# A change to a kernel

A Trainium2 kernel in raw Bass. Each change is traced through the code before it is run; then its result is given, and at the end why.

## The inputs

From the reference program:

~~~python
kernel_name = 'mk_adj_resnorm_d4_adj_64_e7ca5b'
~~~

The reference program's inputs, by name, type and shape:

~~~text
x: float32 [8192, 64]
adj: float32 [8192, 8192]
L0_gnn_t: float32 [1]
L0_gnn_B: float32 [64, 64]
L0_gnn_W1: float32 [65, 256]
L0_gnn_b1: float32 [256]
L0_gnn_W2: float32 [256, 64]
L0_gnn_b2: float32 [64]
L1_gnn_weights: float32 [4, 64, 64]
L1_gnn_bias: float32 [64]
L2_gnn_W: float32 [128, 64]
L2_gnn_b: float32 [64]
L3_gnn_weight: float32 [64, 64]
L3_gnn_bias: float32 [64]
~~~

## The kernel

This version passes the check below. Parts that the changes do not touch are left out, as marked.

~~~python
import math
from collections import namedtuple
import concourse.bass as bass
from concourse import mybir
from concourse.alu_op_type import AluOpType as ALU
Pair = namedtuple("Pair", "c k r kind I J pr opens closes first_of_block")
def block_of(k, r, NB):
    return NB - 1 - r if k % 2 else r
def sweep_groups(k, NB):
    blocks = [block_of(k, r, NB) for r in range(NB)]
    out = []
    if k == 1:
        for r in range(NB):
            single, older = ("S", r, blocks[r:]), ("P", r, blocks[:r])
# ... lines 15 to 17 left out
        order = "D2 D1 D0 D3 D4 P1 D5 P2 D6 P3 D7 P4 P5 P6 P7"
    else:
        order = "D2 D1 D0 D3 D4 P1 D5 P2 P3 D6 P4 D7 P5 P6 P7"
    for name in order.split():
        r = int(name[1:])
# ... lines 23 to 29 stand in the diff
    P = 128
    D = x_cols.shape[0]
    N = x_cols.shape[1]
    BLK = 1024
    NB = N // BLK
    G = N // P
    Q = BLK // P
    NP = 4
    NR = 6
    NH = 3
    NW = 4
    HALF = 512
    HID = w1.shape[1]
# ... lines 43 to 50 left out
    def place(name, shape, dt, at_byte=None):
        size = 2 if dt == bf16 else 4
        for n in shape[1:]:
            size *= n
        off = (at_off[0] + 31) // 32 * 32 if at_byte is None else at_byte
        if at_byte is None:
            at_off[0] = off + size
        return nc.alloc_sbuf_tensor_at(name, shape, dt, offset=off), off
    T, T_at = place("T", [P, G, 2, 2, D], f32r)
    SV, SV_at = place("SV", [P, N], f32)
    O, _ = place("O", [P, G, D], f32)
    raw, raw_at = place("raw", [P, NR, 2, BLK], f32)
    lo, _ = place("lo", [P, NR, 2, BLK], f32r, raw_at)
    hi, _ = place("hi", [P, NH, 2, BLK], f32r)
# ... lines 65 to 79 stand in the diff
    hb_sb, _ = place("hb_sb", [P, 3, HC], f32)
    eye, _ = place("eye", [P, P], f32)
    pick1, _ = place("pick1", [P, D + 1], f32)
    comb2, _ = place("comb2", [P, 2 * D], f32)
# ... lines 84 to 93 stand in the diff
    RD, _ = place("RD", [P, G], f32)
    st1, _ = place("st1", [P, Q], f32)
    st2, _ = place("st2", [P, Q], f32)
    st3, _ = place("st3", [P, Q], f32)
    w_bias, _ = place("w_bias", [P, 1], f32)
    spare, _ = place("spare", [P, 1], f32)
    S, _ = place("S", [P, G, 2 * D], f32r, SV_at)
    block_bytes = Q * 4 * D * 4
    M, _ = place("M", [P, Q, BLK], bf16, T_at + 6 * block_bytes)
    Wf, _ = place("Wf", [P, NW, BLK], f32r, T_at + 4 * block_bytes)
    assert at_off[0] <= nc.sbuf_usable_end, (at_off, nc.sbuf_usable_end)
    sem = nc.alloc_semaphore
    raw_in = [sem(f"raw_in{s}") for s in range(NR)]
    hi_done, lo_done = sem("hi_done"), sem("lo_done")
    hi_used, pair_done = sem("hi_used"), sem("pair_done")
    sv_act, sv_dve = sem("sv_act"), sem("sv_dve")
    ut_act, ut_dve = sem("ut_act"), sem("ut_dve")
    comb_done, psf_free = sem("comb_done"), sem("psf_free")
    h_done, tanh_done = sem("h_done"), sem("tanh_done")
    x_done, tp_done, tt_done, w_done = sem("x_done"), sem("tp_done"), sem("tt_done"), sem("w_done")
    xo_done, tpx_done, tx_done = sem("xo_done"), sem("tpx_done"), sem("tx_done")
    var_ready, sd_ready = sem("var_ready"), sem("sd_ready")
# ... lines 116 to 122 stand in the diff
    pool_ready, const_ready = sem("pool_ready"), sem("const_ready")
    half = [sem(f"half{h}") for h in range(2)]
    rank_done, wt_done, weigh_done = sem("rank_done"), sem("wt_done"), sem("weigh_done")
    ot_done, rows_done, rows_used = sem("ot_done"), sem("rows_done"), sem("rows_used")
    out_ready, out_all = sem("out_ready"), sem("out_all")
    ACC = [nc.alloc_psum_tensor(f"ACC{a}", [P, BLK], f32) for a in range(2)]
    PSF = nc.alloc_psum_tensor("PSF", [P, Q, P], f32)
    PST = nc.alloc_psum_tensor("PST", [P, BLK], f32)[:]
    PSF_flat = PSF[:].rearrange("p q n -> p (q n)")
    def ph(slot):
        return slice(D * slot, D * slot + D)
    def u_slot(k):
        return (k - 1) % 2
    def cols(I):
        return slice(I * BLK, (I + 1) * BLK)
    def gs(I):
        return slice(I * Q, (I + 1) * Q)
    pairs, acc_of, group_end, row_end, group_order = [], {}, {}, {}, []
# ... lines 141 to 151 stand in the diff
                                      J == blocks[0] and pr == 0, J == blocks[-1] and pr == NP - 1, pr == 0))
            group_order.append((k, kind, r))
            group_end[k, kind, r] = row_end[k, r] = pairs[-1].c
    n_pairs = len(pairs)
    last_use = {(p.k, p.J): p.c for p in pairs}
    n_all = n_pairs + NB * NB * NP
    n_chunks = NB * G
    last_acc = acc_of[group_order[-1]]
    row_no = {}
    for k, kind, r in group_order:
        if group_end[k, kind, r] == row_end[k, r]:
            row_no[k, r] = len(row_no)
    v_count = {(k, block_of(k, r, NB)): n + 1 for (k, r), n in row_no.items()}
    at_c = {name: {} for name in ("PE", "DVE", "ACT")}
# ... lines 166 to 171 stand in the diff
        c = row_end[1, r] - 16
        due("PE", c, "hid0", 1, r)
        due("ACT", c + 3, "tanh0", 1, r)
        due("PE", c + 3, "hid1", 1, r)
        due("ACT", c + 6, "tanh1", 1, r)
    for k, kind, r in group_order:
        c = group_end[k, kind, r]
        if k > 1 and kind == "D":
            due("ACT", c - NP + (2 if r == 0 else 0), "st", k, r)
# ... lines 181 to 196 stand in the diff
            due("ACT", c + 9, "root", k, r)
            due("DVE", c + 8, "fin_b", k, r)
            due("PE", c + 10, "tp", k, r)
            due("ACT", c + 13, "tt", k, r)
            due("PE", c + 13, "w02", k, r)
            due("DVE", c + 15, "res", k, r)
        elif k < 5:
            if k == 3:
                due("DVE", c, "whole", k, r)
            if r:
                due("DVE", c + 2, "sum", k, r)
                due("ACT", c + 5, "keep", k, r)
            due("PE", c + 2, "comb", k, r)
            due("DVE", c + 5, "fin_a", k, r)
            if k == 4:
                due("ACT", c + 8, "root", k, r)
                due("DVE", c + 7, "fin_b", k, r)
        elif r < NB - 1:
            due("DVE", c - 3, "whole", k, r)
            due("PE", c - 2, "tpx", k, r)
            due("ACT", c + 1, "tx", k, r)
            if r:
                due("DVE", c + 2, "sum", k, r)
            due("PE", c + 2, "comb", k, r)
            due("DVE", c + 5, "fin_a", k, r)
            due("ACT", c + 7, "root", k, r)
            due("DVE", c + 7, "fin_b", k, r)
            due("ACT", c + 10, "root", k, r)
# ... lines 225 to 233 stand in the diff
            due("ACT", c, "tx", k, r)
            due("DVE", c + 1, "sum", k, r)
            due("PE", c + 3, "comb", k, r)
            due("DVE", c + 7, "fin_a", k, r)
            due("ACT", c + 5, "root", k, r)
            due("DVE", c + 10, "fin_b", k, r)
            due("ACT", c + 8, "root", k, r)
            due("DVE", c + 13, "fin_c", k, r)
            due("PE", c + 11, "tp", k, r)
            due("ACT", c + 12, "tt", k, r)
            due("PE", c + 13, "l3w", k, r)
            due("ACT", c + 14, "s_hi", k, r)
            due("DVE", c + 18, "s_lo", k, r)
    for I in range(NB - 1):
        c = n_pairs + (I + 1) * NP * NB - 1
        due("ACT", c + 2, "ot", 6, I)
        due("PE", c + 4, "rows", 6, I)
        due("DVE", c + 8, "out_a", 6, I)
        due("DVE", c + 9, "out_b", 6, I)
        due("DVE", c + 10, "out_c", 6, I)
        due("DVE", c + 11, "out_d", 6, I)
    def steps(engine, c):
        return at_c[engine].get(c, ())
    def numbered(engine, *names):
        count = {}
        for c in sorted(at_c[engine]):
            for step, k, r in at_c[engine][c]:
# ... lines 261 to 272 stand in the diff
    psf_got = numbered("DVE", "fin_a", "res", "s_lo")
    assert [key[1:] for key in psf_put] == [key[1:] for key in psf_got]
# ... lines 275 to 289 stand in the diff
    held_before, holder = {}, {}
# ... lines 291 to 304 stand in the diff
                    I, o = divmod(c - n_pairs, NB * NP)
                    J, pr = divmod(NB * NP - 1 - o, NP)
                s, before = c % NR, c - NR
                if 0 <= before < n_pairs:
                    sp.wait_ge(pair_done, before + 1)
                elif before >= n_pairs:
                    sp.wait_ge(half[0], 2 * (before - n_pairs) + 2)
                    sp.wait_ge(half[1], 2 * (before - n_pairs) + 2)
                sp.dma_start(raw[:, s], at[(I * NB + J) * NP + pr].rearrange(
                    "p (s i) -> p s i", s=2)).then_inc(raw_in[s], 16)
        @block.gpsimd
        def _(pool):
            for n, src in enumerate((w1_t, b1_c, t_col)):
                pool.dma_start(hb_sb[:, n, :], src).then_inc(c_hid, 16)
            for lo_p in (0, D):
                pool.dma_start(l1w_sb[lo_p:lo_p + D], l1_w).then_inc(c_rest, 16)
                pool.dma_start(l2wb[lo_p:lo_p + D], l2_w[:, D:2 * D]).then_inc(c_rest, 16)
# ... lines 322 to 335 stand in the diff
                nc.gpsimd.memset(T[:, g, 0, 1].bitcast(f32), 1.0)
                nc.gpsimd.memset(T[:, g, 1, 1].bitcast(f32), 0.0).then_inc(pool_ready, 1)
        @block.scalar
        def _(act):
            roots = [0]
            def split_hi(c):
                act.wait_ge(raw_in[c % NR], 16 * (c // NR + 1))
# ... lines 343 to 345 left out
                nc.scalar.copy(hi[:, c % NH], raw[:, c % NR]).then_inc(hi_done, 1)
            def weights(m):
# ... lines 348 to 350 left out
                nc.scalar.activation(Wf[:, m % NW, :], rank_banks[m % 2], ACT.Exp, scale=-LN2,
                                     bias=w_bias[:, 0:1]).then_inc(wt_done, 1)
# ... lines 353 to 356 left out
            def evacuate_out(I):
                act.wait_ge(weigh_done, (I + 1) * G)
                nc.scalar.copy(OT[:], out_acc[I % 2]).then_inc(ot_done, 1)
            def step(what, k, r):
                I, u, v = block_of(k, r, NB), ph(u_slot(k)), ph(1 - u_slot(k))
                if what == "diag":
                    part = v if r < NB - 1 else slice(0, P)
                    act.wait_ge(pair_done, group_end[k, "D", r] + 1)
                    nc.scalar.copy(SV[part, cols(I)], ACC[acc_of[k, "D", r]][part, :]).then_inc(sv_act, 1)
                elif what == "st":
                    act.wait_ge(v_done, v_count[k - 1, I])
                    if k == 3:
                        act.wait_ge(pair_done, d_end[d_turn[k, r] - 2] + 1)
                        src, dst = T[:, gs(I), :, u_slot(k)], ST[d_turn[k, r] % 2][:]
                    else:
# ... lines 372 to 392 stand in the diff
                    else:
                        act.wait_ge(comb_done, combs["comb", k, r])
                    nc.scalar.copy(SV[v, cols(I)], ACC[acc_of[k, "P", r]][v, :]).then_inc(sv_act, 1)
# ... lines 396 to 402 stand in the diff
                    nc.scalar.activation(hT[:, c, :], PST, ACT.Tanh, bias=hb_sb[:, 0, c:c + 1]).then_inc(
                        tanh_done, 1)
                elif what == "root":
                    root()
                elif what == "tt":
                    act.wait_ge(tp_done, tps["tp", k, r])
                    src = PSF_flat if (k, r) == (5, NB - 1) else PST
# ... lines 410 to 427 stand in the diff
                else:
                    weights(2 * (c - n_pairs))
                    weights(2 * (c - n_pairs) + 1)
                for args in steps("ACT", c):
                    step(*args)
# ... lines 433 to 435 left out
            nc.scalar.activation(RD[:], RS[:], ACT.Sqrt).then_inc(sd_ready, 1)
            for I in range(NB):
                act.wait_ge(out_ready, I + 1)
                act.dma_start(out[I], O[:, gs(I), :]).then_inc(out_all, 16)
            act.wait_ge(out_all, 16 * NB)
        @block.vector
        def _(dve):
            links, roots = [0], [0]
            tt, ts = nc.vector.tensor_tensor, nc.vector.tensor_scalar
            stt, copy = nc.vector.scalar_tensor_tensor, nc.vector.tensor_copy
            a0, a1 = ph(0), ph(1)
            def link(ins):
                links[0] += 1
                ins.then_inc(dve_chain, 1)
                dve.wait_ge(dve_chain, links[0])
            def over_feats(col):
                return col.unsqueeze(2).broadcast_to([P, Q, D])
            def over_rows(row):
                return row.unsqueeze(1).broadcast_to([P, Q, D])
            def first_operand(b):
                g = gs(block_of(1, b, NB))
                dve.wait_ge(c_x[b], 16)
                link(copy(T[:, g, 0, 0], O[:, g]))
                tt(T[:, g, 1, 0], O[:, g], T[:, g, 0, 0].bitcast(f32), ALU.subtract).then_inc(t_init, 1)
                dve.wait_ge(c_bias, 16)
                dve.wait_ge(t_init, b + 1)
# ... lines 462 to 477 stand in the diff
                nc.vector.memset(w_bias[:], -LN2 * (127 - CUT + MARK))
                ts(comb4[:], l1w_sb[:, 3, :], 2.0, None, ALU.mult).then_inc(const_ready, 1)
# ... lines 480 to 498 stand in the diff
                if m % 2 == 0:
                    dve.wait_ge(raw_in[c % NR], 16 * (c // NR + 1))
                if m >= Q - 1:
                    dve.wait_ge(rank_done, m - Q + 2)
                for h in range(2):
                    part = slice(h * HALF, (h + 1) * HALF)
                    src = raw[:, c % NR, 1 - m % 2, part]
                    if m % G == 0:
                        ins = ts(M[:, (m + 1) % Q, part], src, 0.0, None, ALU.not_equal)
                    else:
                        dve.wait_ge(half[h], m)
                        ins = stt(M[:, (m + 1) % Q, part], src, 0.0, M[:, m % Q, part], ALU.not_equal, ALU.add)
                    ins.then_inc(half[h], 1)
            def row_sums():
                link(nc.vector.tensor_reduce(st1[:], xr[:], AX, ALU.add))
            def centre():
                row_sums()
                link(stt(xr[:], over_feats(st1[:]), -1.0 / D, xr[:], ALU.mult, ALU.add))
                link(tt(sq[:], xr[:], xr[:], ALU.mult))
                link(nc.vector.tensor_reduce(st1[:], sq[:], AX, ALU.add))
                ts(st1[:], st1[:], 1.0 / D, EPS, ALU.mult, ALU.add).then_inc(var_ready, 1)
            def rooted():
                roots[0] += 1
                dve.wait_ge(sd_ready, roots[0])
            def scale():
                rooted()
                link(nc.vector.reciprocal(st3[:], st2[:]))
# ... lines 526 to 531 stand in the diff
                g, f0, f1 = gs(I), PSF[:, :, 0:D], PSF[:, :, D:2 * D]
                dve.wait_ge(comb_done, combs["comb", k, r])
                if k == 1:
                    link(copy(RS[:, g], PSF[:, :, D]))
                    link(tt(sq[:], PST[:, 0:Q * D].rearrange("p (q d) -> p q d", q=Q), over_feats(RS[:, g]),
                            ALU.mult))
                    tt(xr[:], f0, sq[:], ALU.subtract).then_inc(psf_free, 1)
                    dve.wait_ge(psf_free, psf_put["comb", k, r])
                    link(tt(xr[:], xr[:], O[:, g, :], ALU.add))
                    centre()
                elif k == 2:
                    write_v(k, I, f0).then_inc(v_done, 1)
                    tt(O[:, g, :], O[:, g, :], f1, ALU.add).then_inc(psf_free, 1)
                elif k == 3:
                    link(tt(xr[:], f0, xo[:], ALU.subtract))
                    write_v(k, I, xr[:]).then_inc(v_done, 1)
                    tt(O[:, g, :], O[:, g, :], f1, ALU.add).then_inc(psf_free, 1)
                elif k == 4:
                    tt(xr[:], f0, O[:, g, :], ALU.add).then_inc(psf_free, 1)
                    dve.wait_ge(psf_free, psf_put["comb", k, r])
                    centre()
                else:
                    link(tt(sq[:], f1, over_feats(RD[:, g]), ALU.mult))
                    if r:
# ... lines 556 to 562 stand in the diff
                if k == 5:
                    rooted()
                    link(ts(st3[:], st2[:], L2_EPS, None, ALU.max))
                    link(nc.vector.reciprocal(st3[:], st3[:]))
                    link(stt(xr[:], xr[:], 0.0, over_feats(st3[:]), ALU.max, ALU.mult))
                    link(tt(xr[:], xr[:], xo[:], ALU.add))
                    centre()
                else:
                    ins = scale()
                    if k == 1:
                        ins.then_inc(x_done, 1)
                        dve.wait_ge(x_done, block_of(1, I, NB) + 1)
                    else:
                        link(ins)
                    write_v(k, I, xr[:]).then_inc(v_done, 1)
            def step(what, k, r):
                I, u = block_of(k, r, NB), ph(u_slot(k))
                g = gs(I)
                if what == "consts":
# ... lines 582 to 592 stand in the diff
                    tt(SV[u, cols(I)], SV[u, cols(I)], ACC[acc_of[k, "D", r]][u, :], ALU.add).then_inc(sv_dve, 1)
                elif what == "sum":
                    part = u if k < 5 else slice(0, P)
                    dve.wait_ge(pair_done, group_end[k, "P", r] + 1)
                    dve.wait_ge(sv_act, act_sv["diag", k, r])
                    if r < NB - 1:
                        dve.wait_ge(sv_dve, dve_sv["diag", k, r])
                    tt(SV[part, cols(I)], SV[part, cols(I)], ACC[acc_of[k, "P", r]][part, :], ALU.add).then_inc(
                        sv_dve, 1)
                elif what == "whole":
                    dve.wait_ge(v_done, v_count[1 if k == 3 else 4, I])
                    src = T[:, g, :, 1 if k == 3 else 0].bitcast(f32)
                    ins = tt(xo[:], src[:, :, 0], src[:, :, 1], ALU.add)
                    if k == 5:
# ... lines 607 to 612 stand in the diff
                    fin_b(k, I)
                elif what == "fin_c":
                    link(scale())
                    copy(O[:, g, :], xr[:]).then_inc(x_done, 1)
# ... lines 617 to 622 stand in the diff
                    tt(O[:, g, :], O[:, g, :], over_rows(bias[:, 1, :]), ALU.add).then_inc(res_done, 1)
                elif what == "s_lo":
                    dve.wait_ge(shi_done, r + 1)
                    stt(S[:, g, D:2 * D], PSF[:, :, 0:D], SCALE, S[:, g, 0:D].bitcast(f32), ALU.mult,
                        ALU.subtract).then_inc(s_done, 1)
# ... lines 628 to 637 left out
            def out_a(I):
                dve.wait_ge(rows_done, I + 1)
                tt(xr[:], out_acc[I % 2][:, 0:Q * D].rearrange("p (q d) -> p q d", q=Q), O[:, gs(I), :],
                   ALU.add).then_inc(rows_used, 1)
# ... lines 642 to 657 left out
                for args in steps("DVE", c):
# ... lines 659 to 663 left out
            ts(RS[:], RS[:], 1.0 / D, EPS, ALU.mult, ALU.add).then_inc(var_ready, 1)
            rooted()
            link(nc.vector.reciprocal(RD[:], RD[:]))
            for I in range(NB):
                tt(O[:, gs(I), :], O[:, gs(I), :], over_feats(RD[:, gs(I)]), ALU.mult).then_inc(out_ready, 1)
        @block.tensor
        def _(pe):
            mm = nc.tensor.matmul
# ... lines 672 to 676 left out
            def operand_there(p):
                if p.k == 1:
                    if p.r == 0:
                        pe.wait_ge(t_init, p.c // NP + 1)
                        pe.wait_ge(pool_ready, p.c // NP + 1)
                    elif p.kind == "P":
                        pe.wait_ge(v_done, v_count[1, p.J])
                elif p.kind == "D" or p.k == 5:
                    pe.wait_ge(st_done, act_st["st", p.k, block_of(p.k, p.J, NB)])
                else:
                    pe.wait_ge(v_done, v_count[p.k, p.J])
            def multiply(p):
                k, key = p.k, (p.k, p.kind, p.r)
                acc = ACC[acc_of[key]]
                g = p.J * Q + 2 * p.pr
                if k == 3 and p.kind == "D":
                    ws = [[ST[d_turn[k, p.r] % 2][:, 2 * p.pr + s].rearrange("p t d -> p (t d)")] for s in range(2)]
                else:
# ... lines 695 to 705 stand in the diff
                    for i, w in enumerate(ws[s]):
# ... lines 707 to 728 stand in the diff
                return last
            def pst_free(what, r):
                for (name, k, row), n in pst_turn.items():
                    if n == pst_turn[what, 5, r] - 1:
                        if name == "tp":
                            pe.wait_ge(tt_done, tps[name, k, row])
                        else:
                            pe.wait_ge(tx_done, row + 1)
            def step(what, k, r):
                I = block_of(k, r, NB)
                qs = [slice(I * BLK + q * P, I * BLK + (q + 1) * P) for q in range(Q)]
# ... lines 740 to 746 stand in the diff
                    else:
                        pe.wait_ge(tanh_done, 2 * r + 1)
                    for h in range(2):
                        part = slice(h * HALF, (h + 1) * HALF)
# ... lines 751 to 767 stand in the diff
                    if k == 5:
                        pe.wait_ge(tx_done, r + 1)
                    if psf_put["comb", k, r] > 1:
                        pe.wait_ge(psf_free, psf_put["comb", k, r] - 1)
                    for q in range(Q):
                        if k == 1:
                            part = slice(q * P, (q + 1) * P)
                            mm(PSF[:, q, 0:D + 1], UT[:, part], pick1[:], start=True, stop=False)
                            for c in range(HC):
                                last = mm(PSF[:, q, 0:D], hT[:, c, part], w2_sb[:, c, :], start=False,
                                          stop=c == HC - 1)
                        elif k < 4:
                            last = mm(PSF[:, q, :], SV[:, qs[q]], (comb2, comb3)[k - 2][:], start=True, stop=True)
                        elif k == 4:
                            last = mm(PSF[:, q, 0:D], SV[:, qs[q]], comb4[:], start=True, stop=True)
                        else:
                            mm(PSF[:, q, :], TX[:, q * P:(q + 1) * P], l2w_sb[:], start=True, stop=False)
                            last = mm(PSF[:, q, D:2 * D], SV[:, qs[q]], l2wb[:], start=False, stop=True)
                    last.then_inc(comb_done, 1)
                elif what == "tp":
                    pe.wait_ge(x_done, tps["tp", k, r])
                    if (k, r) == (5, NB - 1):
                        pe.wait_ge(psf_free, psf_put["comb", k, r])
                        transpose(PSF_flat, xr).then_inc(tp_done, 1)
                    else:
                        if k == 5:
                            pst_free(what, r)
                        transpose(PST, xr).then_inc(tp_done, 1)
                elif what in ("w02", "l3w"):
                    pe.wait_ge(tt_done, tps["tp", k, r])
                    pe.wait_ge(psf_free, psf_put[what, k, r] - 1)
                    for q in range(Q):
                        last = mm(PSF[:, q, 0:D], TT[:, q * P:(q + 1) * P], (w02 if what == "w02" else l3w_sb)[:],
                                  start=True, stop=True)
                    last.then_inc(w_done, 1)
                elif what == "tpx":
                    pe.wait_ge(xo_done, r + 1)
                    pst_free(what, r)
                    transpose(PST, xo).then_inc(tpx_done, 1)
                elif what == "rows":
                    rows_out(r)
            def rank(m):
# ... lines 810 to 814 left out
                if m % G:
                    terms += [(1, m % Q, h) for h in range(2)]
                for i, (mat, slot, h) in enumerate(terms):
                    part = slice(h * HALF, (h + 1) * HALF)
                    ins = mm(rank_banks[m % 2][:, part], rank_b[:, mat, :], M[:, slot, part], start=i < 2,
                             stop=i >= len(terms) - 2)
                ins.then_inc(rank_done, 1)
            def weigh(m):
                I, o = divmod(m, G)
                g = G - 1 - o
                if I == 0 and o % Q == 0:
                    pe.wait_ge(s_done, o // Q + 1)
# ... lines 827 to 829 left out
                for h in range(2):
                    part = slice(h * HALF, (h + 1) * HALF)
                    ins = mm(out_acc[I % 2][:, part], S[:, g, :], Wf[:, m % NW, part], start=o == 0, stop=o == G - 1)
                ins.then_inc(weigh_done, 1)
# ... lines 834 to 840 stand in the diff
                multiply(p)
                for args in steps("PE", p.c):
                    step(*args)
            for counter, n in readers(*holder[1 - last_acc]):
                pe.wait_ge(counter, n)
            for m in range(n_chunks):
# ... lines 847 to 852 left out
                if m % 2:
                    for args in steps("PE", n_pairs + m // 2):
                        step(*args)
            weigh(n_chunks - 2)
# ... lines 857 to 863 stand in the diff
    P, BLK = 128, 1024
    c = np.ascontiguousarray
    x, adj = np.asarray(x), np.asarray(adj)
    N, D = x.shape
    NB, Q = N // BLK, BLK // P
# ... lines 869 to 874 stand in the diff
        "x_rows": c(x.reshape(N // P, P, D).transpose(1, 0, 2)),
        "x_cols": c(x.T),
        "t_col": c(np.broadcast_to(np.asarray(L0_gnn_t).reshape(1, 1), (P, HID // P))),
        "b_t": c(np.asarray(L0_gnn_B).T),
        "w1": c(w1[:D]),
        "w1_t": c(w1[D].reshape(HID // P, P).T),
        "b1_c": c(np.asarray(L0_gnn_b1).reshape(HID // P, P).T),
        "w2": c(np.asarray(L0_gnn_W2).reshape(HID // P, P, D).transpose(1, 0, 2)),
        "bias_rows": c(np.broadcast_to(np.stack([np.asarray(b) for b in (
            L0_gnn_b2, L1_gnn_bias, L2_gnn_b, L3_gnn_bias)])[None], (P, 4, D))),
        "l1_w": c(np.asarray(L1_gnn_weights).transpose(1, 0, 2)),
        "l2_w": c(np.asarray(L2_gnn_W).reshape(2, D, D).transpose(1, 0, 2)).reshape(D, 2 * D),
# ... lines 887 to 892 stand in the diff
    out = nc.dram_tensor("out_0", (N // 1024, 128, 8, D), mybir.dt.float32, kind="ExternalOutput").ap()
    graph_layers(nc, *args, out)
def kernel(**inputs):
    import numpy as np
# ... lines 897 to 899 left out
    N, D = inputs["x"].shape
# ... lines 901 to 903 left out
    return np.ascontiguousarray(np.asarray(r.results[0]["out_0"]).transpose(0, 2, 1, 3)).reshape(N, D)
~~~

## The check

Each version is built for the chip and then run in the instruction-level simulator with its race detector on. The run must end, and the outputs must be finite and agree with the reference within bounds. A version can fail by a data race, a semaphore race, a deadlock, NaN or inf, wrong values, a read of memory that it has not written, or a refusal by the build. The simulator fills memory that was never written with NaN and refuses most reads of bytes that still belong to an earlier tile.

## Change 1, to the kernel above

~~~diff
--- before.py
+++ after.py
@@ -23,7 +23,7 @@
         out.append((name[0], r, [blocks[r]] if name[0] == "D" else blocks[:r]))
     return out
 def graph_layers(nc, at, x_rows, x_cols, t_col, b_t, w1, w1_t, b1_c, w2, bias_rows, l1_w, l2_w, l3_w,
-                 ident, rank_mats, out):
+                 ident, rank_mats, drop, out):
     f32, f32r, bf16 = mybir.dt.float32, mybir.dt.float32r, mybir.dt.bfloat16
     ACT = mybir.ActivationFunctionType
     AX = mybir.AxisListType.X
@@ -65,15 +65,17 @@
     UT, UT_at = place("UT", [P, BLK], f32)
     TT, _ = place("TT", [D, BLK], f32, UT_at)
     OT, _ = place("OT", [P, BLK], f32, UT_at)
-    GS, GS_at = place("GS", [P, BLK], f32)
-    ST = [place(f"ST{b}", [P, Q, 2, D], f32r, byte)[0] for b, byte in enumerate((UT_at, GS_at))]
-    TX, _ = place("TX", [D, BLK], f32, GS_at)
+    ST1, GS_at = place("ST1", [P, Q, 2, D], f32r)
+    ST = [place("ST0", [P, Q, 2, D], f32r, UT_at)[0], ST1]
+    TX, _ = place("TX", [D + 1, BLK], f32, GS_at)
     hT, hT_at = place("hT", [P, HC, BLK], f32)
     xr, _ = place("xr", [P, Q, D], f32, hT_at)
     sq, _ = place("sq", [P, Q, D], f32, hT_at + 4 * Q * D)
     xo, _ = place("xo", [P, Q, D], f32, hT_at + 8 * Q * D)
     l1w_sb, _ = place("l1w_sb", [P, 4, D], f32, hT_at)
     rank_f, _ = place("rank_f", [P, 2, P], f32, hT_at + 16 * D)
+    drop_sb, _ = place("drop_sb", [D, P], f32, hT_at + 16 * D + 8 * P)
+    pre, _ = place("pre", [D, 2 * D], f32, hT_at + 16 * D + 12 * P)
     w1_sb, _ = place("w1_sb", [D, HID], f32)
     w2_sb, _ = place("w2_sb", [P, HC, D], f32)
     bt_sb, _ = place("bt_sb", [D, D], f32)
@@ -84,10 +86,10 @@
     comb3, _ = place("comb3", [P, 2 * D], f32)
     comb4, _ = place("comb4", [P, D], f32)
     w02, _ = place("w02", [D, D], f32)
-    l2w_sb, _ = place("l2w_sb", [D, 2 * D], f32)
+    l2w_sb, _ = place("l2w_sb", [D + 1, 2 * D], f32)
     l2wb, _ = place("l2wb", [P, D], f32)
     l3w_sb, _ = place("l3w_sb", [D, D], f32)
-    ones_st, _ = place("ones_st", [P, P], f32r)
+    both, _ = place("both", [P, D], f32)
     rank_b, _ = place("rank_b", [P, 2, P], bf16)
     bias, _ = place("bias", [P, 4, D], f32)
     RS, _ = place("RS", [P, G], f32)
@@ -116,7 +118,7 @@
     v_done, t_init, res_done = sem("v_done"), sem("t_init"), sem("res_done")
     shi_done, s_done = sem("shi_done"), sem("s_done")
     st_done = sem("st_done")
-    gs_done, gs_used = sem("gs_done"), sem("gs_used")
+    mix_done, mix_used = sem("mix_done"), sem("mix_used")
     dve_chain, pool_chain = sem("dve_chain"), sem("pool_chain")
     c_x, c_bias = [sem(f"c_x{b}") for b in range(NB)], sem("c_bias")
     c_hid, c_rest, c_w, c_xc = sem("c_hid"), sem("c_rest"), sem("c_w"), sem("c_xc")
@@ -141,11 +143,8 @@
     turn = 0
     for k in range(1, 6):
         for kind, r, blocks in sweep_groups(k, NB):
-            if k == 1:
-                acc_of[k, kind, r] = 0 if kind == "P" or r == 0 else 1
-            else:
-                acc_of[k, kind, r] = turn % 2
-                turn += 1
+            acc_of[k, kind, r] = turn % 2
+            turn += 1
             for J in blocks:
                 for pr in range(NP):
                     pairs.append(Pair(len(pairs), k, r, kind, block_of(k, r, NB), J, pr,
@@ -166,6 +165,9 @@
     def due(engine, c, step, k, r):
         at_c[engine].setdefault(c, []).append((step, k, r))
     due("DVE", 8, "consts", 1, 0)
+    due("PE", 12, "mix", 1, 0)
+    due("DVE", 16, "mixed", 1, 0)
+    due("DVE", group_end[4, "D", 1], "one", 4, 0)
     for b in range(1, NB):
         due("DVE", (b - 1) * NP, "t_init", 0, b)
     for r in range(NB):
@@ -181,16 +183,18 @@
             if r < NB - 1:
                 due("DVE", c + 2, "diag", k, r)
             due("ACT", c + 3, "diag", k, r)
-        if k == 1 and kind == "P" and r >= 3:
-            due("ACT", c + 3, "early", k, r)
-            due("PE", c + 2, "flush", k, r)
+        if k == 1 and c != row_end[k, r]:
+            due("ACT", c + 3, "ut", k, r)
+            if kind == "P":
+                due("ACT", c + 3, "keep", k, r)
         if c != row_end[k, r]:
             continue
         if k == 1:
-            due("ACT", c + 2, "ut", k, r)
-            if r:
+            if r == 0:
+                due("ACT", c + 2, "ut", k, r)
+            else:
                 due("DVE", c + 2, "ut", k, r)
-            if 0 < r < 3:
+            if kind == "P":
                 due("ACT", c + 2, "keep", k, r)
             due("PE", c + 3, "comb", k, r)
             due("DVE", c + 6, "fin_a", k, r)
@@ -225,9 +229,9 @@
             due("DVE", c + 10, "fin_c", k, r)
             due("PE", c + 11, "tp", k, r)
             due("ACT", c + 14, "tt", k, r)
-            due("PE", c + 14, "l3w", k, r)
-            due("ACT", c + 17, "s_hi", k, r)
-            due("DVE", c + 17, "s_lo", k, r)
+            due("PE", c + 16, "l3w", k, r)
+            due("ACT", c + 20, "s_hi", k, r)
+            due("DVE", c + 19, "s_lo", k, r)
         else:
             due("DVE", c - 3, "whole", k, r)
             due("PE", c - 2, "tpx", k, r)
@@ -261,12 +265,12 @@
                 if step in names:
                     count[step, k, r] = len(count) + 1
         return count
-    act_sv = numbered("ACT", "diag", "early", "keep")
+    act_sv = numbered("ACT", "diag", "keep")
     dve_sv = numbered("DVE", "diag", "sum")
     act_st = numbered("ACT", "st")
     d_turn = {(k, r): n for n, (k, kind, r) in enumerate(key for key in group_order if key[1] == "D")}
     d_end = {n: group_end[k, "D", r] for (k, r), n in d_turn.items()}
-    act_ut = numbered("ACT", "early", "ut")
+    act_ut = numbered("ACT", "ut")
     dve_ut = numbered("DVE", "ut")
     combs = numbered("PE", "comb")
     psf_put = numbered("PE", "comb", "w02", "l3w")
@@ -275,15 +279,13 @@
     tps, whole_no = numbered("PE", "tp"), numbered("DVE", "whole")
     pst_turn = numbered("PE", "tp", "tpx")
     def sv_kept(k, I):
-        r = block_of(k, I, NB)
-        return act_sv["early" if k == 1 and r >= 3 else "keep", k, r]
+        return act_sv["keep", k, block_of(k, I, NB)]
     def readers(k, kind, r):
         if k == 1:
-            if kind == "S":
-                return [(ut_act, act_ut["ut", k, r])] + ([(ut_dve, dve_ut["ut", k, r])] if r >= 3 else [])
-            if r >= 3:
-                return [(sv_act, act_sv["early", k, r]), (ut_act, act_ut["early", k, r])]
-            return [(ut_dve, dve_ut["ut", k, r]), (sv_act, act_sv["keep", k, r])]
+            kept = [(sv_act, act_sv["keep", k, r])] if kind == "P" else []
+            if r and group_end[k, kind, r] == row_end[k, r]:
+                return kept + [(ut_dve, dve_ut["ut", k, r])]
+            return kept + [(ut_act, act_ut["ut", k, r])]
         if kind == "D":
             return [(sv_act, act_sv["diag", k, r])] + ([(sv_dve, dve_sv["diag", k, r])] if r < NB - 1 else [])
         return [(sv_dve, dve_sv["sum", k, r])] + ([(sv_act, act_sv["keep", k, r])] if k < 5 else [])
@@ -291,14 +293,17 @@
     for key in group_order:
         held_before[key] = holder.get(acc_of[key])
         holder[acc_of[key]] = key
-    def dve_sums(p):
-        return (0, 1) if p.k == 1 and p.kind == "P" else ()
     rank_banks = (ACC[1 - last_acc][:], ACC[last_acc][:])
     out_acc = (PST, PSF_flat)
     with nc.Block() as block:
         @block.sync
         def _(sp):
             for c in range(n_all):
+                if c < NB * NP and c % NP == 0:
+                    g = gs(pairs[c].J)
+                    sp.dma_start(O[:, g], x_rows[:, g]).then_inc(c_x[c // NP], 16)
+                    if c == 0:
+                        sp.dma_start(bias[:], bias_rows).then_inc(c_bias, 16)
                 if c < n_pairs:
                     I, J, pr = pairs[c].I, pairs[c].J, pairs[c].pr
                 else:
@@ -322,14 +327,14 @@
             pool.dma_start(rank_f[:], rank_mats).then_inc(c_rest, 16)
             pool.dma_start(eye[:], ident).then_inc(c_rest, 16)
             pool.dma_start(bt_sb[:], b_t).then_inc(c_rest, 16)
-            for dst, src in ((w1_sb[:], w1), (w2_sb[:], w2), (l2w_sb[:], l2_w), (l3w_sb[:], l3_w)):
+            pool.dma_start(drop_sb[:], drop).then_inc(c_rest, 16)
+            for dst, src in ((w1_sb[:], w1), (w2_sb[:], w2), (l2w_sb[0:D], l2_w), (l3w_sb[:], l3_w),
+                             (l2w_sb[D:D + 1, 0:D], bias_rows[0:1, 2, :])):
                 pool.dma_start(dst, src).then_inc(c_w, 16)
             pool.dma_start(SV[0:D, :], x_cols).then_inc(c_xc, 16)
-            nc.gpsimd.memset(ones_st[:, ph(0)].bitcast(f32), 0.0)
-            nc.gpsimd.memset(ones_st[:, ph(1)].bitcast(f32), 1.0)
             nc.gpsimd.memset(pick1[:], 0.0).then_inc(pool_chain, 1)
             pool.wait_ge(pool_chain, 1)
-            nc.gpsimd.memset(pick1[D:D + 1, D:D + 1], 1.0).then_inc(pool_chain, 1)
+            nc.gpsimd.memset(l2w_sb[D:D + 1, D:2 * D], 0.0).then_inc(pool_chain, 1)
             pool.wait_ge(pool_chain, 2)
             for b in range(NB):
                 g = gs(block_of(1, b, NB))
@@ -372,21 +377,12 @@
                         act.wait_ge(pair_done, last_use[k - 1, I] + 1)
                         src, dst = T[:, gs(I), 1, u_slot(k)], T[:, gs(I), 0, 1 - u_slot(k)]
                     nc.scalar.copy(dst, src.bitcast(f32)).then_inc(st_done, 1)
-                elif what == "early":
-                    act.wait_ge(pair_done, group_end[k, "P", r] + 1)
-                    acc = ACC[acc_of[k, "P", r]]
-                    nc.scalar.copy(SV[v, cols(I)], acc[v, :]).then_inc(sv_act, 1)
-                    act.wait_ge(w_done, r)
-                    nc.scalar.copy(UT[u, :], acc[u, :]).then_inc(ut_act, 1)
                 elif what == "ut":
-                    part = slice(0, P) if r < 3 else v
-                    if 0 < r < 3:
-                        act.wait_ge(gs_used, r)
-                    else:
-                        act.wait_ge(pair_done, group_end[k, "S", r] + 1)
+                    kind = "S" if r < 3 else "P"
+                    act.wait_ge(pair_done, group_end[k, kind, r] + 1)
                     if r:
                         act.wait_ge(w_done, r)
-                    nc.scalar.copy(UT[part, :], ACC[acc_of[k, "S", r]][part, :]).then_inc(ut_act, 1)
+                    nc.scalar.copy(UT[:], ACC[acc_of[k, kind, r]][:]).then_inc(ut_act, 1)
                 elif what == "keep":
                     if k == 1:
                         act.wait_ge(pair_done, group_end[k, "P", r] + 1)
@@ -396,7 +392,7 @@
                 elif what in ("tanh0", "tanh1"):
                     c = int(what[-1])
                     if c == 0:
-                        act.wait_ge(const_ready, 1)
+                        act.wait_ge(mix_done, 1)
                         if r:
                             act.wait_ge(res_done, r)
                     act.wait_ge(h_done, 2 * r + c + 1)
@@ -410,18 +406,13 @@
                     nc.scalar.copy(TT[:], src[0:D, :]).then_inc(tt_done, 1)
                 elif what == "tx":
                     act.wait_ge(tpx_done, r + 1)
-                    nc.scalar.copy(TX[:], PST[0:D, :]).then_inc(tx_done, 1)
+                    nc.scalar.copy(TX[0:D, :], PST[0:D, :]).then_inc(tx_done, 1)
                 elif what == "s_hi":
                     act.wait_ge(w_done, NB + r + 1)
                     nc.scalar.activation(S[:, gs(I), 0:D], PSF[:, :, 0:D], ACT.Copy, scale=SCALE).then_inc(
                         shi_done, 1)
                 elif what == "ot":
                     evacuate_out(r)
-            for b in range(NB):
-                g = gs(block_of(1, b, NB))
-                act.dma_start(O[:, g], x_rows[:, g]).then_inc(c_x[b], 16)
-                if b == 0:
-                    act.dma_start(bias[:], bias_rows).then_inc(c_bias, 16)
             for c in range(n_all):
                 if c < n_pairs:
                     split_hi(c)
@@ -462,16 +453,18 @@
                 link(tt(O[:, g], O[:, g], over_rows(bias[:, 0, :]), ALU.add))
             def consts():
                 dve.wait_ge(c_hid, 48)
-                dve.wait_ge(c_rest, 16 * 7)
+                dve.wait_ge(c_rest, 16 * 8)
                 dve.wait_ge(pool_ready, 1)
                 link(tt(hb_sb[:, 0, :], hb_sb[:, 0, :], hb_sb[:, 2, :], ALU.mult))
                 tt(hb_sb[:, 0, :], hb_sb[:, 0, :], hb_sb[:, 1, :], ALU.add)
                 copy(rank_b[:], rank_f[:])
                 copy(pick1[a0, 0:D], bt_sb[:])
+                copy(pick1[a1, D:D + 1], eye[a1, P - 1:P])
                 tt(w02[:], l1w_sb[a0, 0, :], l1w_sb[a0, 2, :], ALU.subtract)
-                copy(comb2[a0, 0:D], eye[a0, 0:D])
-                copy(comb2[a1, 0:D], eye[a1, D:2 * D])
-                tt(comb2[:, D:2 * D], l1w_sb[:, 1, :], l1w_sb[:, 3, :], ALU.subtract)
+                copy(both[a0, :], eye[a0, 0:D])
+                copy(both[a1, :], eye[a1, D:2 * D])
+                copy(pre[:, 0:D], eye[a0, 0:D])
+                tt(pre[:, D:2 * D], l1w_sb[a0, 1, :], l1w_sb[a0, 3, :], ALU.subtract)
                 ts(comb3[a0, 0:D], eye[a0, 0:D], 2.0, None, ALU.mult)
                 ts(comb3[a1, 0:D], eye[a1, D:2 * D], 2.0, None, ALU.mult)
                 ts(comb3[:, D:2 * D], l1w_sb[:, 2, :], 2.0, None, ALU.mult)
@@ -480,19 +473,6 @@
             def split_lo(c):
                 p = pairs[c]
                 dve.wait_ge(hi_done, c + 1)
-                for s in dve_sums(p):
-                    first = p.opens and s == 0
-                    if first:
-                        if p.r > 1:
-                            dve.wait_ge(gs_used, p.r - 1)
-                        link(copy(GS[:], raw[:, c % NR, s]))
-                    else:
-                        ins = tt(GS[:], GS[:], raw[:, c % NR, s], ALU.add)
-                        if p.closes and s == 1:
-                            ins.then_inc(gs_done, 1)
-                            dve.wait_ge(gs_done, p.r)
-                        else:
-                            link(ins)
                 tt(lo[:, c % NR], raw[:, c % NR], hi[:, c % NH].bitcast(f32), ALU.subtract).then_inc(lo_done, 1)
             def count(m):
                 c = n_pairs + m // 2
@@ -526,6 +506,8 @@
                 return tt(xr[:], xr[:], over_feats(st3[:]), ALU.mult)
             def write_v(k, I, src):
                 dst = T[:, gs(I), :, 1 - u_slot(k)]
+                if k == 1:
+                    dst, src = dst[:, :, :, 0:D - 1], src[:, :, 0:D - 1]
                 link(copy(dst[:, :, 0], src))
                 return tt(dst[:, :, 1], src, dst[:, :, 0].bitcast(f32), ALU.subtract)
             def fin_a(k, r, I):
@@ -556,7 +538,6 @@
                         dve.wait_ge(tp_done, tps["tp", k, r - 1])
                     tt(xr[:], f0, sq[:], ALU.add).then_inc(psf_free, 1)
                     dve.wait_ge(psf_free, psf_put["comb", k, r])
-                    link(tt(xr[:], xr[:], over_rows(bias[:, 2, :]), ALU.add))
                     link(stt(sq[:], xr[:], 0.0, xr[:], ALU.max, ALU.mult))
                     nc.vector.tensor_reduce(st1[:], sq[:], AX, ALU.add).then_inc(var_ready, 1)
             def fin_b(k, I):
@@ -582,11 +563,19 @@
                     consts()
                 elif what == "t_init":
                     first_operand(r)
+                elif what == "mixed":
+                    dve.wait_ge(mix_done, 1)
+                    copy(comb2[:], PSF[:, 0, :]).then_inc(mix_used, 1)
+                elif what == "one":
+                    dve.wait_ge(pair_done, group_end[3, "D", NB - 1] + 1)
+                    nc.vector.memset(TX[D:D + 1, :], 1.0)
                 elif what == "ut":
                     kind = "P" if r < 3 else "S"
-                    dve.wait_ge(ut_act, act_ut["ut" if r < 3 else "early", k, r])
+                    dve.wait_ge(ut_act, act_ut["ut", k, r])
+                    if kind == "P":
+                        dve.wait_ge(sv_act, act_sv["keep", k, r])
                     dve.wait_ge(pair_done, group_end[k, kind, r] + 1)
-                    tt(UT[u, :], UT[u, :], ACC[acc_of[k, kind, r]][u, :], ALU.add).then_inc(ut_dve, 1)
+                    tt(UT[:], UT[:], ACC[acc_of[k, kind, r]][:], ALU.add).then_inc(ut_dve, 1)
                 elif what == "diag":
                     dve.wait_ge(pair_done, group_end[k, "D", r] + 1)
                     dve.wait_ge(sv_act, sv_kept(k - 1, I))
@@ -607,6 +596,7 @@
                         ins.then_inc(xo_done, 1)
                     else:
                         link(ins)
+                        link(copy(xo[:, :, D - 1], RS[:, g]))
                 elif what == "fin_a":
                     fin_a(k, r, I)
                 elif what == "fin_b":
@@ -617,6 +607,7 @@
                 elif what == "res":
                     link(ts(RD[:, g], RS[:, g], 1.0, 1.0, ALU.add, ALU.max))
                     nc.vector.reciprocal(RD[:, g], RD[:, g])
+                    copy(RS[:, g], xr[:, :, D - 1])
                     dve.wait_ge(w_done, r + 1)
                     tt(O[:, g, :], xr[:], PSF[:, :, 0:D], ALU.add).then_inc(psf_free, 1)
                     dve.wait_ge(psf_free, psf_put["w02", k, r])
@@ -695,11 +686,9 @@
                     ws = [[T[:, g + s, t].rearrange("p t d -> p (t d)") for t in range(2)] for s in range(2)]
                     if k > 1 and (p.kind == "D" or k == 5):
                         ws = [w[:1] for w in ws]
-                opens = p.opens
-                closes = p.closes and not (k == 1 and p.kind == "S" and p.r in (1, 2))
                 if p.first_of_block:
                     operand_there(p)
-                if opens:
+                if p.opens:
                     open_acc(key)
                 pe.wait_ge(hi_done, p.c + 1)
                 for s in range(2):
@@ -707,22 +696,14 @@
                         for h in range(2):
                             part = slice(h * HALF, (h + 1) * HALF)
                             ins = mm(acc[:, part], w, hi[:, p.c % NH, s, part],
-                                     start=opens and s == 0 and i == 0, stop=False)
+                                     start=p.opens and s == 0 and i == 0, stop=False)
                 ins.then_inc(hi_used, 1)
                 pe.wait_ge(lo_done, p.c + 1)
                 for s in range(2):
                     for h in range(2):
                         part = slice(h * HALF, (h + 1) * HALF)
-                        ins = mm(acc[:, part], ws[s][0], lo[:, p.c % NR, s, part], start=False, stop=closes and s == 1)
+                        ins = mm(acc[:, part], ws[s][0], lo[:, p.c % NR, s, part], start=False, stop=p.closes and s == 1)
                 ins.then_inc(pair_done, 1)
-                if k == 1 and p.kind == "P" and p.r in (1, 2) and p.closes:
-                    flush(p.r, True)
-            def flush(r, last):
-                pe.wait_ge(gs_done, r)
-                for h in range(2):
-                    part = slice(h * HALF, (h + 1) * HALF)
-                    ins = mm(ACC[1][:, part], ones_st[:].bitcast(f32), GS[:, part], start=False, stop=last)
-                ins.then_inc(gs_used, 1)
             def transpose(dst, src):
                 for q in range(Q):
                     last = mm(dst[0:D, q * P:(q + 1) * P], src[:, q, :], eye[:], start=True, stop=True)
@@ -740,7 +721,7 @@
                 if what in ("hid0", "hid1"):
                     c = int(what[-1])
                     if c == 0 and r == 0:
-                        pe.wait_ge(c_w, 64)
+                        pe.wait_ge(c_w, 80)
                         pe.wait_ge(c_xc, 16)
                     elif c == 0:
                         pe.wait_ge(tt_done, r)
@@ -751,17 +732,19 @@
                         last = mm(PST[:, part], w1_sb[:, c * P:(c + 1) * P],
                                   SV[0:D, I * BLK + h * HALF:I * BLK + (h + 1) * HALF], start=True, stop=True)
                     last.then_inc(h_done, 1)
-                elif what == "flush":
-                    flush(r, False)
+                elif what == "mix":
+                    pe.wait_ge(const_ready, 1)
+                    mm(PSF[:, 0, :], drop_sb[:], pre[:], start=True, stop=True).then_inc(mix_done, 1)
                 elif what == "comb":
                     if k == 1:
-                        pe.wait_ge(const_ready, 1)
+                        pe.wait_ge(mix_used, 1)
                         pe.wait_ge(tanh_done, 2 * r + 2)
                         for q in range(Q):
                             mm(PST[:, q * D:(q + 1) * D], SV[0:D, qs[q]], bt_sb[:], start=True, stop=True)
-                        pe.wait_ge(ut_act, act_ut["ut", k, r])
                         if r:
                             pe.wait_ge(ut_dve, dve_ut["ut", k, r])
+                        else:
+                            pe.wait_ge(ut_act, act_ut["ut", k, r])
                     else:
                         pe.wait_ge(sv_act, act_sv["diag", k, r])
                         pe.wait_ge(sv_dve, dve_sv["sum" if r else "diag", k, r])
@@ -834,7 +817,7 @@
             def rows_out(I):
                 pe.wait_ge(ot_done, I + 1)
                 for q in range(Q):
-                    last = mm(out_acc[I % 2][:, q * D:(q + 1) * D], OT[:, q * P:(q + 1) * P], comb2[:, 0:D],
+                    last = mm(out_acc[I % 2][:, q * D:(q + 1) * D], OT[:, q * P:(q + 1) * P], both[:],
                               start=True, stop=True)
                 last.then_inc(rows_done, 1)
             for p in pairs:
@@ -857,7 +840,7 @@
             weigh(n_chunks - 1)
             rows_out(NB - 1)
 _INS = ["at", "x_rows", "x_cols", "t_col", "b_t", "w1", "w1_t", "b1_c", "w2", "bias_rows", "l1_w", "l2_w",
-        "l3_w", "ident", "rank_mats"]
+        "l3_w", "ident", "rank_mats", "drop"]
 def lay_out(x, adj, L0_gnn_t, L0_gnn_B, L0_gnn_W1, L0_gnn_b1, L0_gnn_W2, L0_gnn_b2, L1_gnn_weights,
             L1_gnn_bias, L2_gnn_W, L2_gnn_b, L3_gnn_weight, L3_gnn_bias):
     import numpy as np
@@ -869,6 +852,9 @@
     w1 = np.asarray(L0_gnn_W1)
     HID = w1.shape[1]
     later = np.tril(np.ones((P, P), np.float32), -1) - 256 * np.eye(P, dtype=np.float32)
+    drop = np.eye(D, dtype=np.float32)
+    drop[D - 1] -= 1
+    drop[D - 1, D - 1] = drop[:, D - 1] = 0
     return {
         "at": c(adj.reshape(NB, BLK, NB, 4, Q // 4, P).transpose(0, 2, 3, 5, 4, 1)).reshape(
             NB * NB * 4, P, (Q // 4) * BLK),
@@ -887,6 +873,7 @@
         "l3_w": c(np.asarray(L3_gnn_weight)),
         "ident": np.eye(P, dtype=np.float32),
         "rank_mats": c(np.stack([later, 1 - later], 1)),
+        "drop": c(np.tile(drop, (1, 2))),
     }
 def build(nc, arrays, N, D):
     args = [nc.dram_tensor(f"in_{n}", arrays[n].shape, mybir.dt.float32, kind="ExternalInput").ap() for n in _INS]
~~~

### Trace

1. Hunks in order.
- New `drop` argument.
- `GS` becomes `ST1`; `TX` gains row D. `drop_sb` and `pre` are laid inside `hT`; `l2w_sb` gains a row; `ones_st` becomes `both`.
- `gs_*` semaphores become `mix_*`.
- `acc_of` alternates for k=1 too.
- New dues `mix`, `mixed`, `one`; `early` and `flush` become `ut` and `keep`.
- k=5 dues for l3w, s_hi and s_lo move.
- `readers` and `sv_kept` rewritten; `dve_sums` gone.
- The `x_rows` and bias DMAs move from ACT to SP. Pool loads and memsets change.
- ACT `ut`, DVE `consts`, `write_v`, `whole`, `res`; PE `mix`, `comb`, `rows_out`; host `drop`.

2. Space. `ST1` is 8\*2\*64\*4 = 4096 bytes, equal to `GS`; `both` is 256 against 512 for `ones_st`; `l2w_sb` keeps its 512 bytes per partition. No growth. Inside `hT`, `rank_f` spans 1024..2048, `drop_sb` 2048..2560, `pre` 2560..3072; `l1w_sb` ends at 1024. No overlap among them.

3. Who protects `drop_sb` and `pre` from `hT`? The first tanh waits `mix_done` 1. The mix matmul waits `const_ready`, which DVE raises after its writes to `pre`. DVE waited `c_rest` 16\*8: two l1w, two l2wb, rank_f, eye, bt, drop make 8. `c_w` counts five DMAs, 80. Both counts agree.

4. The degree. For k=1, v is slot 1, memset to 1.0 (hi) and 0.0 (lo) by Pool. `write_v` now writes columns 0..62 only, so column 63 stays 1 and 0. Row 127 of every k=1 accumulator is therefore the sum of hi+lo over its blocks. `UT[:]` adds the S and P groups; `copy(pick1[a1, D:D + 1], eye[a1, P - 1:P])` selects row 127. In columns 0..D-1, rows 64..126 meet zeros from the Pool memset, ordered by `pool_ready`. All rows of `UT` are written, hence finite.

5. Is feature 63 of A·v1 lost? `drop` has rows 0..62 identity, row 63 equal to -1, column 63 zero, tiled twice. The product gives `comb2[i] = pre[i] - pre[63]` for i<63 and 0 for i=63, in both halves. v1 is centred then scaled, so feature 63 is minus the sum of the others. `SV` holds the diagonal block's lo products in one half and its hi products, with the other blocks' products, in the other at k=2, and each half meets the same matrix. The values hold. In `whole` at k=3 the missing column is restored from `RS`, which `res` filled from `xr`; the degree was consumed by the linked `ts` into `RD` before that copy. `res_done` follows the copy, so the next tanh cannot overwrite `xr` early.

6. `comb2` and PSF. Mix writes `PSF[:, 0, :]` at PE 12; DVE copies at 16 and raises `mix_used`; the first comb waits it. DVE `consts` is at 8, before PE 12 in dependence. PE at 12 needs t_init 4, given at DVE 8. No cycle.

7. Accumulators at k=1. Groups: S0, S1, P1, S2, P2, P3, S3, ..., P7, S7, fifteen in all, as the `ut` branches imply; the lines that build the order are partly left out. S2 opens on the buffer of S1, whose reader is ACT `ut` at S1's end+3, while P1 has 4 pairs. P1 is read by ACT `keep` and then by DVE `ut`, ordered by the `sv_act` wait. For r≥3 the P group is read twice by ACT, and DVE reads the other accumulator. D2 of k=2 takes P7's buffer and waits both ACT counters; D1 takes S7's and waits `ut_dve`. Every reader is named.

8. Does `ut` overwrite TT too early, or stall for ever? Tightest is r=3: P3 has 12 pairs, so ACT `ut` stands at row_end 2+15 and waits `w_done` 3; PE issues that w02 at +13, with ACT `tt` at +13 before it. S3 opens at +13 on P2's buffer, freed at +2. No cycle. The wait also covers the former comb's read of UT.

9. `sv_kept` at k=2: DVE diag runs for r<7, so `block_of(1, I)` is 7..1 and `keep` exists for each.

10. SP loads. `first_operand(b)` runs at DVE 4(b-1) and waits a DMA that SP reaches at c=4b, after passing the raw wait for 4b-1, that is pair_done 4b-6. For b=2 this is 2, for b=3 it is 6, for b=7 it is 22. Pairs up to 4b-7 belong to blocks ≤ b-2, already initialised and split. `pairs[c].J` equals `block_of(1,b)`. No deadlock.

11. TX row 64. ST1 is last read in the k=3 D groups. DVE `one` waits the end of the last D group of k=3, then memsets partition 64. ACT `tx` writes only 0:D. The k=5 comb waits a later `sv_dve`, so the memset has completed. `l2w_sb[D]` holds bias 2 (DMA, `c_w`) and zeros (Pool, before `pool_ready`), so f0 gains the bias and f1 gains 0; the removed DVE bias add is replaced. K is 65 on both operands from partition 0.

12. The k=5 timing. With rows 12 pairs apart, comb(r+1) is at c+14, now before l3w(r) at c+16; formerly they tied. Does the PSF turn assertion fail? fin_a(r+1) is at c+17 and s_lo(r) at c+19: the same swap. At spacing 20: l3w 16, comb 22; s_lo 19, fin_a 25. The orders agree.

13. Can that swap hang? PE at c+16 waits psf_free from fin_a(r+1) at DVE c+17; `split_lo(c+17)` needs ACT's hi, which needs hi_used c+15. DVE at c+19 waits s_hi at ACT c+20, whose split needs hi_used c+18; PE is free again after fin_a and has its lo for c+17. ACT root at c+19 uses fin_a's var_ready. The tie at DVE c+19 runs s_lo first and fin_b next. TT is next written at c+26. It closes.

14. `both` replaces `comb2` in `rows_out`, written in `consts` with the same stacked identity. Partition starts of 64 for Pool and DVE writes match their inputs. The DVE adds and copies take one PSUM input each.

15. Weighing: no fault survives. The riskiest access is l3w(r) into PSF behind comb(r+1), closed by `pe.wait_ge(psf_free, psf_put[what, k, r] - 1)` with matching put and get orders. What remains is rounding in the reconstructed feature and the left-out lines. The forecast is a pass.

Verdict before the run: it passes the check (chance of passing: 80 in 100).

### Result

The version passed the check. It also gave the right result on a Trainium2 chip.

## Why change 1 passed

A near version failed with a data race:

~~~text
PsumBankConflict: PSUM bank conflict (core 0): Activation READ(ACC0) and the earlier DVE READ(ACC0) both use PSUM bank 0, partitions 64-95, and nothing orders them: the earlier instruction is DVE instruction #125 and engine Activation is only synchronized with DVE instructions through #122.
Prior Instruction I-8127 : DVE TensorTensor wait:S[pair_done]>=64 out=[dt.float32@UT_55_set:[[1024, 128], [1, 1024]]] in=[dt.float32@UT_55_set:[[1024, 128], [1, 1024]], dt.float32@ACC0_set:[[1024, 128], [1, 1024]]] op=AluOpType.add  update:S[ut_dve]++1
[cut]
~~~

From that version to this one:

~~~diff
--- before.py
+++ after.py
@@ -573,4 +573,6 @@
                     kind = "P" if r < 3 else "S"
                     dve.wait_ge(ut_act, act_ut["ut", k, r])
+                    if kind == "P":
+                        dve.wait_ge(sv_act, act_sv["keep", k, r])
                     dve.wait_ge(pair_done, group_end[k, kind, r] + 1)
                     tt(UT[:], UT[:], ACC[acc_of[k, kind, r]][:], ALU.add).then_inc(ut_dve, 1)
~~~

The easiest place to break is row 1 or 2 of the first sweep, where ACT `keep` and DVE `ut` both read the accumulator of the same "P" group. Before the change, DVE added only `ACC[...][u, :]`, partitions 0-63, while `keep` copied `[v, :]`, partitions 64-127. These are different quadrants, so the two reads could overlap. The change makes DVE read all 128 partitions, and both steps are due at `c + 2`. The passing version orders them with `dve.wait_ge(sv_act, act_sv["keep", k, r])` under `if kind == "P"`. For r >= 3 ACT does both reads of the "P" group, and DVE reads the "S" accumulator.

The near version lacks exactly that wait. Its message names the DVE add with `wait:S[pair_done]>=64` and an ACT read of ACC0, partitions 64-95. S0 has 32 pairs, S1 has 28 and P1 has 4, so P1 ends at count 64. Alternation gives S0, S1, P1 the accumulators 0, 1, 0. The ACT read is likely `keep` of row 1, as its instruction is cut off.

The rule comes from the Trainium skill's PSUM page: two engines on one bank and quadrant collide, reads against reads included. The message applies it.

The trace in hindsight. Step 7 decided it: "P1 is read by ACT `keep` and then by DVE `ut`, ordered by the `sv_act` wait". It does not say that the old half-partition reads made such a wait unnecessary. The recount gives 15 groups, P7 on accumulator 1 and S7 on 0, eight `c_rest` loads, and SP waits of 2, 6 and 22 for b = 2, 3 and 7. Step 7 rests partly on the left-out group order, and step 13 on the left-out waits of `split_hi`. The pass settles the doubts on the swapped `l3w` and `comb` turns and on the reconstructed feature for the run made, in the simulator and on the chip.

To carry over. When a change widens an engine's PSUM read from some partitions to all, check each other engine reading that bank for quadrants that were disjoint before and now need a semaphore wait.
